# Selective state-space block joined with a quantised gated feed-forward branch

A Trainium2 kernel in raw Bass, and a series of changes to it. Each change is traced through the code, then its result is given.

The kernel handles two batches; in each, the 1024 channels of the state-space branch are scanned in two halves of four 128-channel blocks over 16 states. The sync queue loads weights and rows and stores the intermediate tiles, PE does projections, transposes and feed-forward matmuls into PSUM, ACT does exponentials, logarithms and tanh, DVE does scans, sums and gates, and Pool forms the scan inputs in `ub`. Softplus is built from |v|, exp, 1 + exp and log, with the tiles of `soft_tmp` as scratch. Feed-forward steps are interleaved with the scan, and a gated output is added to `x` at the end of each batch. Each engine has its own instruction stream, and semaphore counts, several of them with starting credits, order every shared tile.

## The inputs

The reference program's inputs, by name, type and shape:

~~~text
L0_attn_hidden_states: float32 [2, 1024, 512]
L0_attn_in_proj_w: float32 [512, 2048]
L0_attn_conv_w: float32 [1024, 4]
L0_attn_conv_b: float32 [1024]
L0_attn_x_proj_w: float32 [64, 1024]
L0_attn_dt_proj_w: float32 [1024, 32]
L0_attn_dt_bias: float32 [1024]
L0_attn_A_log: float32 [1024, 16]
L0_attn_D_param: float32 [1024]
L0_attn_out_proj_w: float32 [512, 1024]
L0_attn_dt_ln_w: float32 [32]
L0_attn_B_ln_w: float32 [16]
L0_attn_C_ln_w: float32 [16]
L0_ffn_gate_q: int32 [1376, 512]
L0_ffn_gate_scale: float32 [1376]
L0_ffn_gate_A: float32 [512, 32]
L0_ffn_gate_B: float32 [32, 1376]
L0_ffn_up_q: int32 [1376, 512]
L0_ffn_up_scale: float32 [1376]
L0_ffn_up_A: float32 [512, 32]
L0_ffn_up_B: float32 [32, 1376]
L0_ffn_down_q: int32 [512, 1376]
L0_ffn_down_scale: float32 [512]
L0_ffn_down_A: float32 [1376, 32]
L0_ffn_down_B: float32 [32, 512]
~~~

## The kernel

This version passes the check below. Parts that the changes do not touch are left out, as marked.

~~~python
from contextlib import ExitStack
import numpy as np
import concourse.bass as bass
from concourse import mybir
F32 = mybir.dt.float32
I32 = mybir.dt.int32
ALU = mybir.AluOpType
ACT = mybir.ActivationFunctionType
AX = mybir.AxisListType
P = 128
NB, L, H = 2, 1024, 512
D, NS, R, KC = 1024, 16, 32, 4
E = R + 2 * NS
I = 1376
IT = 11
IM = 126
HK, DB, TB = H // P, D // P, L // P
HALVES, DH = 2, DB // 2
CH = L // HALVES
JD = CH // P
LN_EPS, RMS_EPS = 1e-5, 1e-6
Q_ZERO, Q_STEP, LR_SCALE = 7.5, 0.005, 0.02
CW, CB, DTB, DP, AL = 0, KC, KC + 1, KC + 2, KC + 3
NCC = AL + NS
W_HALF = IT + DH
W_USES = DB + HALVES * W_HALF
FILL = 3
LATE = IT - FILL
STEPS = [("z", i, s) for i in range(DH) for s in range(2 * HK)] + [("d", j, s) for j in range(CH // P)
                                                                  for s in range(IT)]
QUARTERS = 4 * (NS - LATE)
REST = 6
def steps_of(p, h):
    steps = STEPS if h else STEPS[:-REST]
    return steps[len(steps) * p // QUARTERS:len(steps) * (p + 1) // QUARTERS]
def ends(p, h):
    done = []
    for kind, i, s in steps_of(p, h):
        if kind == "z" and s % HK == HK - 1:
            done.append(("z", i, s // HK))
        if kind == "d" and s == IT - 1:
            done.append(("d", i, 0))
    return done
SP_LATE = [("B", 9), ("Z", 0), ("B", 10), ("Z", 1), ("B", 11), ("z", 0, 0), ("Z", 2), ("z", 0, 1),
           ("B", 12), ("z", 1, 0), ("Z", 3), ("z", 1, 1), ("z", 2, 0), ("B", 13), ("z", 2, 1), ("z", 3, 0),
           ("B", 14), ("z", 3, 1), ("G", 0), ("w",), ("B", 15), ("d", 0, 0), ("d", 1, 0), ("W",), ("back",), ("G", 1),
           ("d", 2, 0), ("d", 3, 0)]
T_ACT = TB + 2
T_DVE = HALVES * NS * TB
YA = 6
YG = 3
YD = TB - YA
Y_ORDER = [2, 0, 3, 4, 5, 1, 6, 7]
def y_order(n):
    return list(range(TB)) if n == NS - 1 else Y_ORDER
def y_pos(n, tb):
    return y_order(n).index(tb)
TD_HALF = (NS - 1) * YD + TB
TC_HALF = (NS - 1) * YA
SCRATCH = 2048
LR_USES = 3 * IT
QD = 3
def prepared(m):
    return range(IT * m // (DB - 1), IT * (m + 1) // (DB - 1)) if m + 1 < DB else range(0)
A_USES = DB
M_HALF = 2 * IT + 2 * DH + JD
TH_TURNS = [DH // 2 + JD // 2, DH // 2 + JD // 2 - 1, DH // 2, DH // 2, 1]
M_USES = HALVES * M_HALF + TB
def build(nc, x, w_in, chan, w_x, w_dt, ln_w, w_out, gu_q, gu_s, dn_q, dn_s, lr_a, lr_b, out):
    ctx = ExitStack()
    with ctx:
        def sb(name, shape, dt=F32):
            return ctx.enter_context(nc.sbuf_tensor(name, shape, dt))
        def sem(name):
            return ctx.enter_context(nc.semaphore(name))
        w_gu = nc.dram_tensor("w_gu_scratch", [IT, P, 2 * HK * IM], F32).ap()
        ss_rows = nc.dram_tensor("ss_rows_scratch", [NB, E, L], F32).ap()
        z_rows = nc.dram_tensor("z_scratch", [NB, DB, P, L], F32).ap()
        g_rows = nc.dram_tensor("g_scratch", [NB, L, H], F32).ap()
# ... lines 80 to 116 left out
        WT = 2 * HK * IM
# ... lines 118 to 122 left out
        w_is = w_ts[:, :, 0:HK * P].rearrange("p t (k j) -> p t k j", k=HK)
        hc = cc[:, :, CW:CB + 1]
        negA = cc[:, :, AL:AL + NS]
        dt_slot = (DB + W_HALF + 1) % 2
        ssT1 = [w_ts[c * R:(c + 1) * R, dt_slot, 0:CH] for c in range(HALVES)]
        wdt1 = [w_ts[c * R:(c + 1) * R, dt_slot, CH:CH + DH * P] for c in range(HALVES)]
        yc_pairs = [yc[:, g, 0:2, :].rearrange("p a c -> p (a c)") for g in range(2)]
        psA = ctx.enter_context(nc.psum_tensor("psA", [P, 2, L], F32))
        psT = ctx.enter_context(nc.psum_tensor("psT", [P, 2, 512], F32))
        psM = ctx.enter_context(nc.psum_tensor("psM", [P, 2, 512], F32))
        s_past = sem("s_past")
        s_const = sem("s_const")
        s_fc = sem("s_fc")
# ... lines 136 to 194 left out
        s_fd = sem("s_fd")
        s_th = sem("s_th")
        s_ths = [sem(f"s_ths{t}") for t in range(5)]
        s_yb = sem("s_yb")
        s_ybr = sem("s_ybr")
        s_zl = sem("s_zl")
        s_y = sem("s_y")
        s_wo = sem("s_wo")
        s_xg = sem("s_xg")
        s_gl = sem("s_gl")
        s_sp = sem("s_sp")
        s_o = sem("s_o")
        s_out = sem("s_out")
        CREDITS = {
# ... lines 209 to 215 left out
        def t_use(b, j):
            return b * T_ACT + j
        def t_group(b, h, n, tb):
            return b * T_DVE + h * (NS * TB) + n * TB + tb
        def summed(b, h, n, tb):
            at = n * YD + tb if n < NS - 1 else (NS - 1) * YD + y_pos(n, tb)
            return (b * HALVES + h) * TD_HALF + at
        def by_dve(n, tb):
            return n == NS - 1 or tb < YD
        def ring(n, e):
            return (2 * n + e) % 3
        def copied(b, h, n, tb):
            return (b * HALVES + h) * TC_HALF + n * YA + tb - YD
        def gathered(b, h, n):
            return 16 * ((b * HALVES + h) * (NS - 2) + n)
        def a_use(b, j):
            return b * A_USES + j
        def w_use(b, off):
            return b * W_USES + off
        def landed(b, off):
            return b * (8 * W_USES) + 16 * (off // 2 + 1)
        def w_half(h, n):
            return DB + h * W_HALF + n
        def m_half(b, h, j):
            return b * M_USES + h * M_HALF + j
        def unit(b, h, n, i):
            return b * (HALVES * NS * DH) + h * NS * DH + n * DH + i
        def fg_use(b, h, n):
            return b * (HALVES * W_HALF) + h * W_HALF + n
        def m_late(b, h, kind, i, c):
            return m_half(b, h, 2 * IT + (2 * i + c if kind == "z" else 2 * DH + i))
        def th_done(b, h, kind, i, c):
            return (b * HALVES + h) * (IT + 2 * DH + JD) + IT + (2 * i + c if kind == "z" else 2 * DH + i) + 1
        def th_slot(h, kind, i, c):
            if kind == "d":
                return i % 2 if i + 1 < JD else 4
            if i % 2 == 0:
                return c
            off = w_half(h, IT + i)
            return 2 + (off + c) % 2
        def th_turn(kind, i):
            if kind == "d" and i + 1 == JD:
                return 0
            return i // 2 if kind == "z" else DH // 2 + i // 2
        def th_stored(b, h, t, n):
            return 16 * ((b * HALVES + h) * TH_TURNS[t] + n + 2)
        def soft_tmp(h, i):
            late = yc_pairs if h else [hb[:, DH, :], hb[:, DH + 3, :]]
            return dtx[:, i, :], ([ub[:, 0, :], ub[:, 1, :]] + late)[i]
        def log_tile(h, i):
            return psA[:, i, :] if i < 2 else soft_tmp(h, i)[1]
        def blk(b, h, i):
            return b * DB + h * DH + i
        def lr_bank(part):
            return psM[:, 1, :] if part == 0 else psT[:, part - 1, :]
        def b_loads(b, h, pair):
            return b * (16 * HALVES * NS // 2) + (16 * (h * NS // 2 + 1)) + pair * 16
        def give_credits(engine, name):
            for s, n in CREDITS[name]:
                engine.sem_inc(s, n)
        def after_wait(engine):
            engine.sem_inc(s_past, 1)
        block = ctx.enter_context(nc.Block())
        @block.sync
        def _(sp):
            give_credits(sp, "sync")
            def load_x(b):
                for c in range(HALVES):
                    sp.dma_start(yT[:, c * JD:(c + 1) * JD, :],
                                 x[b, c * CH:(c + 1) * CH, :].rearrange("(a p) h -> p a h", p=P)).then_inc(s_x[c], 16)
            def load_small():
                sp.dma_start(wx, w_x).then_inc(s_wx, 16)
                for c in range(HALVES):
                    sp.dma_start(wdt[c], w_dt[:, 0:DH * P]).then_inc(s_wdt, 16)
            def load_w_in(b, m):
                sp.wait_ge(s_wp, w_use(b, m) + 1)
                sp.dma_start(w_is[:, m % 2, :, :], w_in[m]).then_inc(s_w[m % 2], 16)
            def load_q(turn):
                t = turn % QD
                sp.wait_ge(s_deq, turn + 1)
                if turn % 2 == 0:
                    sp.dma_start(qs[t], gu_q[turn // 2]).then_inc(s_q[t], 16)
                else:
                    sp.dma_start(qs[t][0:IM, 0:H], dn_q[turn // 2]).then_inc(s_q[t], 16)
# ... lines 300 to 312 left out
            for b in range(NB):
# ... lines 314 to 320 left out
                def load_g(n, off, t):
                    sp.wait_ge(s_wp, w_use(b, off) + 1)
                    sp.dma_start(w_ts[:, t, 0:WT], w_gu[n]).then_inc(s_w[t], 16)
                if b == 0:
                    for t in range(QD):
                        sp.wait_ge(s_wst[t], 16 + 16 * len(range(t, IT, QD)))
                for t in range(2):
                    load_g(t, w_half(0, t), t)
                sp.wait_ge(s_bc, b + 1)
                sp.dma_start(ss_rows[b, R:R + NS, :], ssB).then_inc(s_bst, 16)
                sp.wait_ge(s_tact, t_use(b, TB + 2) + 2)
                for c in range(HALVES):
                    sp.dma_start(ss_rows[b, 0:R, c * CH:(c + 1) * CH], ssT[c]).then_inc(s_bst, 16)
                sp.wait_ge(s_bst, 48 * b + 48)
                after_wait(sp)
                for h in range(HALVES):
                    def load_b(n, t):
                        sp.wait_ge(s_u, unit(b, h, n, 0) + 4)
                        sp.dma_start(bn[:, t, :], ss_rows[b, bass.ds(n + R, 1), :].to_broadcast([P, L])).then_inc(s_B[t], 16)
                    def load_z(i):
                        off = w_half(h, IT + i)
                        sp.wait_ge(s_wp, w_use(b, off) + 1)
                        sp.dma_start(w_is[:, off % 2, :, :], w_in[DB + h * DH + i]).then_inc(s_w[off % 2], 16)
                    def store(kind, i, c):
                        t = th_slot(h, kind, i, c)
                        sp.wait_ge(s_mf, m_late(b, h, kind, i, c) + 3)
                        if kind == "z":
                            place = z_rows[b, h * DH + i, :, c * CH:(c + 1) * CH]
                        else:
                            place = g_rows[b, (h * JD + i) * P:(h * JD + i + 1) * P, :]
                        sp.dma_start(place, th_tiles[t]).then_inc(s_ths[t], 16)
                    load_b(0, 0)
                    for n in range(2, FILL):
                        load_g(n, w_half(h, n), w_half(h, n) % 2)
                    with sp.Fori(0, LATE // 2) as g:
                        for t in range(2):
                            load_g(2 * g + (FILL + t), 2 * g + (w_half(h, FILL) + t), (w_half(h, FILL) + t) % 2)
                            load_b(2 * g + (1 + t), 1 - t)
                    for what in SP_LATE:
# ... lines 360 to 363 left out
                        elif what[0] == "G":
                            if h + 1 < HALVES:
                                t = 2 + w_half(h + 1, what[1]) % 2
                                sp.wait_ge(s_ths[t], th_stored(b, h, t, DH // 2 - 1))
                                if what[1]:
                                    sp.wait_ge(s_dtp, blk(b, h + 1, DH))
                                load_g(what[1], w_half(h + 1, what[1]), w_half(h + 1, what[1]) % 2)
                        elif what[0] == "back":
                            sp.wait_ge(s_tfd, t_group(b, h, NS - 1, 0))
                            sp.wait_ge(s_yacc[0], gathered(b, h, NS - 2))
                            for t in range(4):
                                sp.wait_ge(s_ths[t], th_stored(b, h, t, DH // 2 - 1))
                            for i in range(DH):
                                sp.dma_start(hb[:, i, :], z_rows[b, h * DH + i]).then_inc(s_zl, 16)
                        elif what[0] == "w":
                            if h + 1 < HALVES:
                                sp.wait_ge(s_wp, w_use(b, w_half(h + 1, 1)) + 1)
                                sp.wait_ge(s_ths[2 + dt_slot], th_stored(b, h, 2 + dt_slot, DH // 2 - 1))
                                for c in range(HALVES):
                                    sp.dma_start(ssT1[c], ss_rows[b, 0:R, c * CH:(c + 1) * CH]).then_inc(s_wdt, 16)
                                    sp.dma_start(wdt1[c], w_dt[:, DH * P:]).then_inc(s_wdt, 16)
                        elif what[0] == "W":
                            if h + 1 == HALVES:
                                sp.wait_ge(s_a, unit(b, HALVES, 0, 0))
                                sp.wait_ge(s_yacc[0], gathered(b, h, NS - 2))
                                sp.dma_start(w_o, w_out).then_inc(s_wo, 16)
                        else:
                            store(*what)
                sp.wait_ge(s_u, unit(b, HALVES, 0, 0) + 8)
                for t in (0, 1, 4):
                    sp.wait_ge(s_ths[t], th_stored(b, HALVES - 1, t, TH_TURNS[t] - 1))
                sp.dma_start(gt, g_rows[b].rearrange("(a p) h -> p a h", p=P)).then_inc(s_gl, 16)
                sp.wait_ge(s_fd, b * TB + TB)
                sp.dma_start(xt, x[b].rearrange("(a p) h -> p a h", p=P)).then_inc(s_xg, 16)
                if b + 1 < NB:
                    sp.wait_ge(s_tfd, t_group(b, HALVES, 0, 0))
                    load_small()
                    sp.wait_ge(s_yb, blk(b, HALVES, 0))
                    load_x(b + 1)
                    load_w_in(b + 1, 0)
                    load_w_in(b + 1, 1)
                with sp.Fori(0, TB) as tb:
                    sp.wait_ge(s_o, b * TB + tb + 1)
                    sp.dma_start(out[b, bass.ts(tb, P), :], xt[:, tb, :]).then_inc(s_out, 16)
            sp.wait_ge(s_out, NB * TB * 16 + 16)
        @block.gpsimd
        def _(pool):
            give_credits(pool, "gpsimd")
            pool.memset(ident[:, :], 0.0).then_inc(s_ident, 1)
            pool.wait_ge(s_ident, 1)
            pool.affine_select(out=ident[:, :], in_=ident[:, :], compare_op=ALU.not_equal, fill=1.0,
                               base=0, pattern=[[-1, P]], channel_multiplier=1).then_inc(s_ident, 1)
            def layer_norm(b):
                for tb in range(TB):
                    if tb % JD == 0:
                        pool.wait_ge(s_nm, HALVES * b + tb // JD + 1)
                        after_wait(pool)
                    pool.tensor_scalar(yT[:, tb, :], yT[:, tb, :], rs[:, tb:tb + 1], nm[:, tb:tb + 1],
                                       ALU.mult, ALU.add).then_inc(s_xn, 1)
            layer_norm(0)
            for b in range(NB):
                for h in range(HALVES):
                    def input(n, t, i):
                        pool.wait_ge(s_scan, unit(b, h, n, i) + 1)
                        pool.tensor_tensor(ub[:, i % 2, :], dtx[:, i, :], bn[:, t, :], ALU.mult).then_inc(s_u, 1)
                    if h == 0:
                        k = blk(b, h, 1)
                        e, w = soft_tmp(h, 1)
                        pool.wait_ge(s_e, k + 1)
                        pool.wait_ge(s_e1, k)
                        pool.tensor_scalar(w, e, 1.0, None, ALU.add).then_inc(s_e1, 1)
                    pool.wait_ge(s_B[0], b_loads(b, h, 0))
                    for i in range(DH):
                        pool.wait_ge(s_dtx, blk(b, h, i) + 1)
                        input(0, 0, i)
                    def gather_y(n, e):
                        pool.wait_ge(s_tcp, copied(b, h, n, YD + e * YG + YG))
                        pool.wait_ge(s_yacc[e], gathered(b, h, n - 1))
                        pool.dma_start(yT[:, YD + e * YG:YD + e * YG + YG, :].rearrange("p a c -> p (a c)"),
                                       yc[:, ring(n, e), :, :].rearrange("p a c -> p (a c)"),
                                       accum_op=ALU.add).then_inc(s_yacc[e], 16)
                    for n in range(1, NS):
                        pool.wait_ge(s_B[n % 2], b_loads(b, h, n // 2))
                        for i in range(DH):
                            input(n, n % 2, i)
# ... lines 449 to 452 left out
                    gather_y(NS - 2, 1)
                pool.wait_ge(s_xg, 16 * b + 16)
                after_wait(pool)
                def add_x(tb):
                    pool.wait_ge(s_mf, m_half(b, HALVES, 0) + tb + 3)
                    pool.tensor_tensor(xt[:, tb, :], xt[:, tb, :], gt[:, tb, :], ALU.add).then_inc(s_o, 1)
                for tb in range(TB):
                    add_x(tb)
# ... lines 461 to 463 left out
        def _(act):
# ... lines 465 to 478 left out
            for b in range(NB):
                def start_conv(m):
                    act.wait_ge(s_wp, w_use(b, m) + 3)
                    act.wait_ge(s_xc, b * DB + m + 1)
                    act.activation(tmp[:, m % 2, :], psA[:, m % 2, :], ACT.Identity,
                                   bias=hc[:, m, KC:KC + 1], scale=hc[:, m, KC - 1:KC]).then_inc(s_acc, 1)
# ... lines 485 to 509 left out
                for h in range(HALVES):
                    def relu_abs(h, i):
                        k = blk(b, h, i)
                        e, w = soft_tmp(h, i)
                        v = psA[:, i % 2, :]
                        bias = cc[:, h * DH + i, DTB:DTB + 1]
                        act.wait_ge(s_dtp, k + 1)
                        if b and k % DB == 0:
                            act.wait_ge(s_o, b * TB)
                        act.activation(e, v, ACT.Abs, bias=bias).then_inc(s_abs, 1)
                        if h or i > 1:
                            if h == 0:
                                act.wait_ge(s_dtr, k)
                            act.activation(dt[:, i, :], v, ACT.Relu, bias=bias).then_inc(s_dtr, 1)
                    def exp_abs(h, i):
                        k = blk(b, h, i)
                        e, w = soft_tmp(h, i)
                        act.wait_ge(s_abs, k + 1)
                        act.activation(e, e, ACT.Exp, scale=-1.0).then_inc(s_e, 1)
                    def one_plus(h, i):
                        k = blk(b, h, i)
                        e, w = soft_tmp(h, i)
                        act.wait_ge(s_e, k + 1)
                        if h and i > 1:
                            act.wait_ge(s_yacc[3 - i], gathered(b, h - 1, NS - 5 + i))
                        if h == 0 and i == 2:
                            act.wait_ge(s_e1, k)
                        act.activation(w, e, ACT.Identity, bias=1.0).then_inc(s_e1, 1)
                    def log(h, i):
                        k = blk(b, h, i)
                        act.wait_ge(s_e1, k + 1)
                        if i > 1:
                            act.wait_ge(s_nd, k + 1)
                        act.activation(log_tile(h, i), soft_tmp(h, i)[1], ACT.Ln).then_inc(s_ln, 1)
                    def decay(n, i):
                        act.wait_ge(s_scan, unit(b, h, n, i) + 1)
                        act.activation(psA[:, i % 2, :], dt[:, i, :], ACT.Exp,
                                       scale=negA[:, h * DH + i, bass.ds(n, 1)]).then_inc(s_a, 1)
                    def tanh_gate(n, t):
                        act.wait_ge(s_fg, fg_use(b, h, n) + 1)
                        act.activation(th[0:IM, t, :], psM[0:IM, 0, :], ACT.Tanh, scale=0.5).then_inc(s_th, 1)
                    def scale_y(n, tb):
                        act.wait_ge(s_tfd, t_group(b, h, n, y_pos(n, tb)) + 1)
                        if n == 0:
                            if h:
                                act.wait_ge(s_yb, blk(b, h, 0))
                            to = yT[:, tb, :]
                        else:
                            e, a = divmod(tb - YD, YG)
                            if 2 * n + e == 3 and a == 0:
                                act.wait_ge(s_ths[4], th_stored(b, h, 4, -1))
                            if 2 * n + e > 4:
                                act.wait_ge(s_yacc[1 - e], gathered(b, h, (2 * n + e - 3) // 2))
                            to = yc[:, ring(n, e), a, :]
                        act.activation(to, psT[:, y_pos(n, tb) % 2, :], ACT.Copy,
                                       scale=ssm[:, tb, R + NS + n:R + NS + n + 1]).then_inc(s_tcp, 1)
                    def ahead(n):
                        tanh_gate(n, n % 2)
                    def tanh_late(h, kind, i, c):
                        t, bank = th_slot(h, kind, i, c), c if kind == "z" else i % 2
                        if kind == "d":
                            act.wait_ge(s_fd, b * TB + h * JD + i + 1)
                        elif c == 0:
                            act.wait_ge(s_fg, fg_use(b, h, IT + i) + 1)
                        else:
                            act.wait_ge(s_wp, w_use(b, w_half(h, IT + i)) + 3)
                        if kind == "z" and i == 0:
                            n = IT - 1 - (IT - 1 - c) % 2
                            act.wait_ge(s_mf, m_half(b, h, 2 * n + 1) + 3)
                        else:
                            act.wait_ge(s_ths[t], th_stored(b, h, t, th_turn(kind, i) - 1))
                            if t == 4:
                                act.wait_ge(s_yacc[1], gathered(b, h, NS - 3))
                        act.activation(th_tiles[t], psM[:, bank, :], ACT.Tanh, scale=0.5).then_inc(s_th, 1)
                    if h == 0:
                        for t in range(2):
                            act.wait_ge(s_ths[t], th_stored(b, h, t, -1))
                        for i in range(2):
                            relu_abs(0, i)
                        exp_abs(0, 0)
                        one_plus(0, 0)
                        exp_abs(0, 1)
                        for i in range(2, DH):
                            relu_abs(0, i)
                            exp_abs(0, i)
                            one_plus(0, i)
                        ahead(0)
                    act.wait_ge(s_dtr, blk(b, h, DH))
                    for i in range(DH):
                        log(h, i)
                    if h:
                        tanh_late(h - 1, "d", JD - 1, 0)
                        for t in range(2):
                            act.wait_ge(s_ths[t], th_stored(b, h, t, -1))
                        ahead(0)
                    for i in range(DH):
                        act.wait_ge(s_dt, blk(b, h, i) + 1)
                        decay(0, i)
                        if i == 1:
                            ahead(1)
                    ahead(2)
                    decay(1, 0)
                    for n in range(LATE):
                        for i in range(DH):
                            decay(n + 1 + (i + 1) // DH, (i + 1) % DH)
# ... lines 615 to 619 left out
                    for p in range(QUARTERS):
# ... lines 621 to 627 left out
                                scale_y(LATE + p // 4, tb)
                        i = p - (QUARTERS - DH - 1)
                        if h + 1 < HALVES and i >= 0:
                            if i < DH:
                                relu_abs(h + 1, i)
                            if i > 0:
                                exp_abs(h + 1, i - 1)
                                one_plus(h + 1, i - 1)
                    for what in ends(QUARTERS - 1, h):
                        tanh_late(h, *what)
                if b + 1 < NB:
                    layer_norm(b + 1)
        @block.tensor
        def _(pe):
            give_credits(pe, "tensor")
            def layer_norm(b, tb):
                pe.wait_ge(s_xn, b * TB + tb + 1)
                pe.wait_ge(s_tact, t_use(b, tb) + 1)
                for k in range(HK):
                    mm = pe.transpose(psT[:, tb % 2, k * P:(k + 1) * P], yT[:, tb, k * P:(k + 1) * P], ident[:, :])
                mm.then_inc(s_tfa, 1)
            def in_proj(t, dst, c):
                for k in range(HK):
                    mm = pe.matmul(psA[:, dst, c * 512:(c + 1) * 512], w_is[:, t, k, :],
                                   xnT[:, k, c * 512:(c + 1) * 512], start=(k == 0), stop=(k == HK - 1))
                return mm
            def low_rank(j):
                pe.wait_ge(s_lrr, 3 * j + 3)
                at = slice(j * IM, (j + 1) * IM)
                rows = slice(2 * R, 3 * R)
                pe.matmul(lr_bank(2)[0:IM, :], la[rows, at], lb[rows, 0:H], start=True, stop=True).then_inc(s_lr, 1)
                for k in range(HK):
                    for gu in range(2):
                        rows = slice(gu * R, (gu + 1) * R)
                        mm = pe.matmul(lr_bank(gu)[:, k * IM:(k + 1) * IM], la[rows, k * P:(k + 1) * P],
                                       lb[rows, at], start=True, stop=True)
                        if k == HK - 1:
                            mm.then_inc(s_lr, 1)
            def gate_up(b, h, n, t, q, land):
                gu = q // 2
                if q == 0:
                    pe.wait_ge(s_w[t], land)
                if q % 2 == 0:
                    pe.wait_ge(s_mf, m_half(b, h, 2 * n + gu) + 1)
                for k in range(2 * (q % 2), 2 * (q % 2) + 2):
                    at = (gu * HK + k) * IM
                    mm = pe.matmul(psM[0:IM, gu, :], w_ts[:, t, at:at + IM],
                                   xnT[:, k, h * CH:(h + 1) * CH], start=(k == 0), stop=(k == HK - 1))
                if q % 2 == 1:
                    mm.then_inc(s_fg if gu == 0 else s_wp, 1)
            pe.wait_ge(s_ident, 2)
            for tb in range(TB):
                layer_norm(0, tb)
            for b in range(NB):
                def x_part(m):
                    pe.wait_ge(s_w[m % 2], landed(b, m))
                    pe.wait_ge(s_af, a_use(b, m) + 1)
                    for c in range(HALVES):
                        if m == 0:
                            pe.wait_ge(s_tact, t_use(b, (c + 1) * JD) + 2)
                        mm = in_proj(m % 2, m % 2, c)
                    mm.then_inc(s_wp, 1)
                def x_proj(k):
                    pe.wait_ge(s_xc, b * DB + k + 3)
                    for c in range(2):
                        mm = pe.matmul(psM[c * E:(c + 1) * E, 0, :], wx[:, k, :], xc[:, k, c * CH:(c + 1) * CH],
                                       start=(k == 0), stop=(k == DB - 1))
                    return mm
# ... lines 696 to 727 left out
                def turn_b_rows():
                    pe.wait_ge(s_sn, 2 * b + 2)
                    for a in range(TB):
                        mm = pe.transpose(psT[0:NS, a // JD, a % JD * P:(a % JD + 1) * P], ssm[:, a, R:R + NS],
                                          ident[:, :])
                    mm.then_inc(s_bt, 1)
                for h in range(HALVES + 1):
# ... lines 735 to 747 left out
                    def turn_back(i):
                        pe.wait_ge(s_tdve, summed(b, h, 0, 0))
                        pe.wait_ge(s_ybr, blk(b, h - 1, i) + 1)
                        for tb in range(TB):
                            mm = pe.transpose(psT[:, tb // 4, tb % 4 * P:(tb % 4 + 1) * P],
                                              yT[:, tb, i * P:(i + 1) * P], ident[:, :])
                        mm.then_inc(s_yb, 1)
# ... lines 755 to 771 left out
                    def z_part(i, step):
# ... lines 773 to 780 left out
                        if k == HK - 1:
                            mm.then_inc(s_fg if c == 0 else s_wp, 1)
                    def down(h, j, k):
                        if k == 0:
                            pe.wait_ge(s_mf, m_late(b, h, "d", j, 0) + 1)
                        if k == IT - 1 and j == 0:
                            pe.wait_ge(s_mf, m_half(b, h, 2 * IT - 1) + 3)
                        mm = pe.matmul(psM[:, j % 2, :], hid[0:IM, k, j * P:(j + 1) * P], w_dn[0:IM, k, :],
                                       start=(k == 0), stop=(k == IT - 1))
                        if k == IT - 1:
                            mm.then_inc(s_fd, 1)
                    if h == HALVES:
                        break
                    def ahead(n):
                        for q in range(4):
                            gate_up(b, h, n, w_half(h, n) % 2, q, landed(b, w_half(h, n)))
# ... lines 797 to 800 left out
                        for i in range(2, DH):
                            dt_proj(0, i)
                        for q in range(1, 4):
                            gate_up(b, 0, 0, 0, q, landed(b, w_half(0, 0)))
                        pe.wait_ge(s_bc, b + 1)
                    else:
                        turn_back(0)
                        for kind, j, k in STEPS[-REST:]:
                            down(h - 1, j, k)
                        for i in range(1, DH):
                            turn_back(i)
                            gate_up(b, h, 0, w_half(h, 0) % 2, i - 1, landed(b, w_half(h, 0)))
                        gate_up(b, h, 0, w_half(h, 0) % 2, DH - 1, landed(b, w_half(h, 0)))
                    for n in range(1, FILL):
                        ahead(n)
                    for n in range(LATE):
                        for q in range(4):
                            turn(n, n % 2, Y_ORDER[2 * q])
                            turn(n, n % 2, Y_ORDER[2 * q + 1])
# ... lines 820 to 833 left out
                def out_part(tb, ks):
                    if ks[0] == 0:
                        pe.wait_ge(s_mf, m_half(b, HALVES, 0) + tb + 1)
                    for k in ks:
                        if tb == 0:
                            pe.wait_ge(s_y, b * DB + k + 2)
                        mm = pe.matmul(psM[:, tb % 2, :], xc[:, k, tb * P:(tb + 1) * P], w_o[:, k, :],
                                       start=(k == 0), stop=(k == DB - 1))
# ... lines 842 to 858 left out
        def _(dve):
            give_credits(dve, "vector")
            def stt(out, in0, scalar, in1, op0, op1):
                return dve.scalar_tensor_tensor(out=out, in0=in0, scalar=scalar, in1=in1, op0=op0, op1=op1)
# ... lines 863 to 870 left out
            def scale_shift(b, c):
                k, half = HALVES * b + c, slice(c * JD, (c + 1) * JD)
                dve.wait_ge(s_std, k + 1)
                dve.reciprocal(rs[:, half], rs[:, half]).then_inc(s_rstd, 1)
                dve.wait_ge(s_rstd, k + 1)
                stt(nm[:, half], mv[:, half, 0], -1.0, rs[:, half], ALU.mult, ALU.mult).then_inc(s_nm, 1)
            def dequantise(j):
                t, turn = j % QD, 2 * j
# ... lines 879 to 889 left out
                stt(w_dn[0:IM, j, :], qs[turn % QD][0:IM, 0:H], -Q_ZERO, scales[0:IM, 2 * IT * IM:], ALU.add,
                    ALU.mult).then_inc(s_deq, 1)
            def add_low_rank(j):
                dve.wait_ge(s_deq, 2 * j + 2 + QD)
                for gu in range(2):
                    w = wf[:, j % QD, gu * HK * IM:(gu + 1) * HK * IM]
                    dve.wait_ge(s_lr, 3 * j + gu + 2)
                    stt(w, lr_bank(gu)[:, 0:HK * IM], LR_SCALE, w, ALU.mult, ALU.add).then_inc(s_lrr, 1)
                w = w_dn[0:IM, j, :]
                stt(w, lr_bank(2)[0:IM, :], LR_SCALE, w, ALU.mult, ALU.add).then_inc(s_lrr, 1)
            psT_row = psT[:, :, :].rearrange("p a c -> p (a c)")
            for c in range(HALVES):
                statistics(0, c)
                scale_shift(0, c)
            dve.wait_ge(s_negA, 1)
            dve.tensor_scalar(negA, negA, -1.0, None, ALU.mult).then_inc(s_prep, 1)
            dve.wait_ge(s_fc, 64)
            dve.tensor_scalar(scales, scales, Q_STEP, None, ALU.mult).then_inc(s_scl, 1)
            dve.wait_ge(s_scl, 1)
            for b in range(NB):
# ... lines 910 to 944 left out
                for h in range(HALVES + 1):
                    def lost(h, i):
                        k = blk(b, h, i)
                        e, w = soft_tmp(h, i)
                        dve.wait_ge(s_e1, k + 1)
                        stt(e, w, -1.0, e, ALU.add, ALU.subtract).then_inc(s_nd, 1)
                        dve.wait_ge(s_nd, k + 1)
                        dve.wait_ge(s_dtr, k + 1)
                        dve.tensor_tensor(dt[:, i, :], dt[:, i, :], e, ALU.subtract).then_inc(s_rl, 1)
                    def relu(i):
                        k = blk(b, 0, i)
                        dve.wait_ge(s_abs, k + 1)
                        dve.tensor_scalar(dt[:, i, :], psA[:, i % 2, :], cc[:, i, DTB:DTB + 1], 0.0,
                                          ALU.add, ALU.max).then_inc(s_dtr, 1)
                    def drive(i):
                        k = blk(b, h, i)
                        dve.wait_ge(s_rl, k + 1)
                        dve.wait_ge(s_ln, k + 1)
                        dve.tensor_tensor(dt[:, i, :], log_tile(h, i), dt[:, i, :], ALU.add).then_inc(s_dt, 1)
                        dve.wait_ge(s_dt, k + 1)
                        dve.tensor_tensor(dtx[:, i, :], dt[:, i, :], xc[:, h * DH + i, :], ALU.mult).then_inc(s_dtx, 1)
                    def finish_y(i):
                        k, m = blk(b, h - 1, i), (h - 1) * DH + i
                        dve.wait_ge(s_yb, k + 1)
                        stt(xc[:, m, :], xc[:, m, :], cc[:, m, DP:DP + 1], psT_row, ALU.mult, ALU.add).then_inc(s_ybr, 1)
                        dve.wait_ge(s_zl, 16 * blk(b, h, 0))
                        dve.wait_ge(s_ybr, k + 2)
                        stt(xc[:, m, :], xc[:, m, :], 0.5, tmp[:, i, :], ALU.mult, ALU.mult).then_inc(s_y, 1)
                    def scan(n, t, i):
                        dve.wait_ge(s_a, unit(b, h, n, i) + 1)
                        dve.wait_ge(s_u, unit(b, h, n, i) + 9)
                        if i == 0 and n > 1:
                            dve.wait_ge(s_tfd, t_group(b, h, n - 1, 0))
                        dve.tensor_tensor_scan(hb[:, t * DH + i, :], psA[:, i % 2, :], ub[:, i % 2, :], 0.0,
                                               ALU.mult, ALU.add).then_inc(s_scan, 1)
                    def add_y(n, tb):
                        at = y_pos(n, tb)
                        dve.wait_ge(s_tfd, t_group(b, h, n, at) + 1)
                        if n > 0:
                            if tb < YD:
# ... lines 985 to 987 left out
                            stt(yT[:, tb, :], psT[:, at % 2, :], ssm[:, tb, R + NS + n:R + NS + n + 1], yT[:, tb, :],
                                ALU.mult, ALU.add).then_inc(s_tdve, 1)
                        else:
                            dve.tensor_scalar(yT[:, tb, :], psT[:, at % 2, :], ssm[:, tb, R + NS:R + NS + 1], None,
                                              ALU.mult).then_inc(s_tdve, 1)
                    def silu_gate(n, t):
                        dve.wait_ge(s_th, (b * HALVES + h) * (IT + 2 * DH + JD) + n + 1)
                        stt(th[0:IM, t, :], th[0:IM, t, :], 1.0, psM[0:IM, 0, :], ALU.add, ALU.mult).then_inc(s_mf, 1)
                    def hidden(n, t):
                        dve.wait_ge(s_wp, w_use(b, n + w_half(h, 0)) + 3)
                        dve.wait_ge(s_mf, m_half(b, h, 2 * n) + 3)
                        stt(hid[0:IM, n, :], th[0:IM, t, :], 0.5, psM[0:IM, 1, :], ALU.mult, ALU.mult).then_inc(s_mf, 1)
                    def silu_late(h, kind, i, c):
                        t, bank = th_slot(h, kind, i, c), c if kind == "z" else i % 2
                        dve.wait_ge(s_th, th_done(b, h, kind, i, c))
                        stt(th_tiles[t], th_tiles[t], 1.0, psM[:, bank, :], ALU.add, ALU.mult).then_inc(s_mf, 1)
# ... lines 1004 to 1038 left out
                        scan(0, 0, 3)
                        silu_gate(2, 0)
                    else:
                        finish_y(0)
                        lost(1, 3)
                        finish_y(1)
                        finish_y(2)
                        silu_late(0, "d", JD - 1, 0)
                        finish_y(3)
                        drive(0)
                        silu_gate(0, 0)
                        drive(1)
                        scan(0, 0, 0)
                        hidden(0, 0)
                        drive(2)
                        scan(0, 0, 1)
                        silu_gate(1, 1)
                        drive(3)
                        scan(0, 0, 2)
                        hidden(1, 1)
                        scan(0, 0, 3)
                        silu_gate(2, 0)
                    if h == 0:
                        dve.wait_ge(s_tfa, t_use(b, TB))
                    else:
                        dve.wait_ge(s_yb, blk(b, h, 0))
                    for n in range(LATE):
                        slot(n)
# ... lines 1067 to 1075 left out
                        if by_dve(n, y_order(n)[2 * q + 1]):
                            add_y(n, y_order(n)[2 * q + 1])
                        if p == 0:
                            hidden(IT - 1, (IT - 1) % 2)
                        if h + 1 < HALVES and n == NS - 1 and q > 0:
                            lost(h + 1, q - 1)
                    for what in ends(QUARTERS - 1, h):
                        silu_late(h, *what)
                dve.wait_ge(s_gl, 16 * b + 16)
                for tb in range(TB):
                    dve.wait_ge(s_sp, b * TB + tb + 1)
                    stt(gt[:, tb, :], psM[:, tb % 2, :], 0.5, gt[:, tb, :], ALU.mult, ALU.mult).then_inc(s_mf, 1)
                    if b + 1 < NB and tb == 2:
                        for c in range(HALVES):
# ... lines 1090 to 1093 left out
def kernel(**inputs):
    import concourse.bacc as bacc
    from concourse.bass_utils import run_bass_kernel_spmd
    def arr(name):
        return np.asarray(inputs[name])
    def pad(a, axis):
        width = [(0, 0)] * a.ndim
        width[axis] = (0, IT * IM - I)
        return np.pad(a, width)
    def wide(a):
        return np.pad(a, ((0, 0), (0, IT * IM - a.shape[1])))
    def per_channel(a):
        return a.reshape(DB, P, -1).transpose(1, 0, 2)
    def ffn_in(q):
        return pad(q, 0).reshape(IT, IM, HK, P).transpose(0, 3, 2, 1)
    A, F = "L0_attn_", "L0_ffn_"
# ... lines 1110 to 1127 left out
    args = [nc.dram_tensor(n, a.shape, mybir.dt.from_np(a.dtype), kind="ExternalInput").ap() for n, a in data.items()]
    args.append(nc.dram_tensor("out_dram", (NB, L, H), F32, kind="ExternalOutput").ap())
# ... lines 1130 to 1133 left out
~~~

## The check

Each version is built for the chip and then run in the instruction-level simulator with its race detector on. The run must end, and the outputs must be finite and agree with the reference within bounds. A version can fail by a data race (a PSUM bank conflict among them), a semaphore race, a deadlock, NaN or inf, wrong values, a read of memory that it has not written, or a refusal by the build. The simulator fills memory that was never written with NaN and refuses most reads of bytes that still belong to an earlier tile.

## Change 1, to the kernel above

~~~diff
--- before.py
+++ after.py
@@ -427,11 +427,11 @@
                         pool.wait_ge(s_scan, unit(b, h, n, i) + 1)
                         pool.tensor_tensor(ub[:, i % 2, :], dtx[:, i, :], bn[:, t, :], ALU.mult).then_inc(s_u, 1)
                     if h == 0:
-                        k = blk(b, h, 1)
-                        e, w = soft_tmp(h, 1)
-                        pool.wait_ge(s_e, k + 1)
-                        pool.wait_ge(s_e1, k)
-                        pool.tensor_scalar(w, e, 1.0, None, ALU.add).then_inc(s_e1, 1)
+                        for i in range(DH):
+                            k = blk(b, h, i)
+                            e, w = soft_tmp(h, i)
+                            pool.wait_ge(s_e, k + 1)
+                            pool.tensor_scalar(w, e, 1.0, None, ALU.add).then_inc(s_e1, 1)
                     pool.wait_ge(s_B[0], b_loads(b, h, 0))
                     for i in range(DH):
                         pool.wait_ge(s_dtx, blk(b, h, i) + 1)
@@ -526,14 +526,13 @@
                         e, w = soft_tmp(h, i)
                         act.wait_ge(s_abs, k + 1)
                         act.activation(e, e, ACT.Exp, scale=-1.0).then_inc(s_e, 1)
-                    def one_plus(h, i):
+                    def one_plus_exp(h, i):
                         k = blk(b, h, i)
                         e, w = soft_tmp(h, i)
+                        exp_abs(h, i)
                         act.wait_ge(s_e, k + 1)
-                        if h and i > 1:
+                        if i > 1:
                             act.wait_ge(s_yacc[3 - i], gathered(b, h - 1, NS - 5 + i))
-                        if h == 0 and i == 2:
-                            act.wait_ge(s_e1, k)
                         act.activation(w, e, ACT.Identity, bias=1.0).then_inc(s_e1, 1)
                     def log(h, i):
                         k = blk(b, h, i)
@@ -586,13 +585,11 @@
                             act.wait_ge(s_ths[t], th_stored(b, h, t, -1))
                         for i in range(2):
                             relu_abs(0, i)
-                        exp_abs(0, 0)
-                        one_plus(0, 0)
-                        exp_abs(0, 1)
+                        for i in range(2):
+                            exp_abs(0, i)
                         for i in range(2, DH):
                             relu_abs(0, i)
                             exp_abs(0, i)
-                            one_plus(0, i)
                         ahead(0)
                     act.wait_ge(s_dtr, blk(b, h, DH))
                     for i in range(DH):
@@ -631,8 +628,7 @@
                             if i < DH:
                                 relu_abs(h + 1, i)
                             if i > 0:
-                                exp_abs(h + 1, i - 1)
-                                one_plus(h + 1, i - 1)
+                                one_plus_exp(h + 1, i - 1)
                     for what in ends(QUARTERS - 1, h):
                         tanh_late(h, *what)
                 if b + 1 < NB:
@@ -654,8 +650,6 @@
             def low_rank(j):
                 pe.wait_ge(s_lrr, 3 * j + 3)
                 at = slice(j * IM, (j + 1) * IM)
-                rows = slice(2 * R, 3 * R)
-                pe.matmul(lr_bank(2)[0:IM, :], la[rows, at], lb[rows, 0:H], start=True, stop=True).then_inc(s_lr, 1)
                 for k in range(HK):
                     for gu in range(2):
                         rows = slice(gu * R, (gu + 1) * R)
@@ -663,6 +657,8 @@
                                        lb[rows, at], start=True, stop=True)
                         if k == HK - 1:
                             mm.then_inc(s_lr, 1)
+                rows = slice(2 * R, 3 * R)
+                pe.matmul(lr_bank(2)[0:IM, :], la[rows, at], lb[rows, 0:H], start=True, stop=True).then_inc(s_lr, 1)
             def gate_up(b, h, n, t, q, land):
                 gu = q // 2
                 if q == 0:
@@ -893,9 +889,10 @@
                 dve.wait_ge(s_deq, 2 * j + 2 + QD)
                 for gu in range(2):
                     w = wf[:, j % QD, gu * HK * IM:(gu + 1) * HK * IM]
-                    dve.wait_ge(s_lr, 3 * j + gu + 2)
+                    dve.wait_ge(s_lr, 3 * j + gu + 1)
                     stt(w, lr_bank(gu)[:, 0:HK * IM], LR_SCALE, w, ALU.mult, ALU.add).then_inc(s_lrr, 1)
                 w = w_dn[0:IM, j, :]
+                dve.wait_ge(s_lr, 3 * j + 3)
                 stt(w, lr_bank(2)[0:IM, :], LR_SCALE, w, ALU.mult, ALU.add).then_inc(s_lrr, 1)
             psT_row = psT[:, :, :].rearrange("p a c -> p (a c)")
             for c in range(HALVES):
~~~

The change gives Pool the 1 + exp step of all four half-0 blocks, merges `exp_abs` and `one_plus` for half 1, and moves the `lr_bank(2)` matmul last in `low_rank`. Two things are to be checked: whether earlier users of each `soft_tmp(0, i)` tile finish before Pool writes it, and whether each `s_lr` wait in `add_low_rank` covers the bank read next.

`soft_tmp(0, i)` makes `w` `ub[:, 0, :]`, `ub[:, 1, :]`, `hb[:, 4, :]` and `hb[:, 7, :]` in turn. Pool waits for `s_e` at `k + 1`, raised by ACT's Exp, and ACT's queue is strict FIFO, so each wait ACT passed earlier precedes Pool's write. For batch 1 these include `act.wait_ge(s_o, b * TB)`: eight `add_x` steps, each behind an `s_mf` increment that DVE issues after its scans and after `add_y` awaited `s_tfd` for state 15. The tiles are free by then. ACT's four half-0 Exps await no `s_e1`, so Pool supplies counts 1 to 4 for `log` without a circle.

`low_rank` now raises `s_lr` after bank 0's last matmul, after bank 1's, then after bank 2's. The Trainium skill, "PSUM — Partial Sum Buffer", states that matmuls complete in program order, so `3j + 1`, `3j + 2` and `3j + 3` mean banks 0, 1 and 2. `3 * j + gu + 1` and `3 * j + 3` are those counts. The banks are `psM[:, 1, :]`, `psT[:, 0, :]` and `psT[:, 1, :]`, so DVE reads one while PE fills another.

Verdict: it passes the check.

Result: the version passed the check.

## Change 2, on top of change 1

~~~diff
--- before.py
+++ after.py
@@ -43,7 +43,7 @@
     return done
 SP_LATE = [("B", 9), ("Z", 0), ("B", 10), ("Z", 1), ("B", 11), ("z", 0, 0), ("Z", 2), ("z", 0, 1),
            ("B", 12), ("z", 1, 0), ("Z", 3), ("z", 1, 1), ("z", 2, 0), ("B", 13), ("z", 2, 1), ("z", 3, 0),
-           ("B", 14), ("z", 3, 1), ("G", 0), ("w",), ("B", 15), ("d", 0, 0), ("d", 1, 0), ("W",), ("back",), ("G", 1),
+           ("B", 14), ("z", 3, 1), ("G", 0), ("w",), ("B", 15), ("d", 0, 0), ("d", 1, 0), ("B0",), ("b",), ("W",), ("back",), ("G", 1),
            ("d", 2, 0), ("d", 3, 0)]
 T_ACT = TB + 2
 T_DVE = HALVES * NS * TB
@@ -126,6 +126,7 @@
         dt_slot = (DB + W_HALF + 1) % 2
         ssT1 = [w_ts[c * R:(c + 1) * R, dt_slot, 0:CH] for c in range(HALVES)]
         wdt1 = [w_ts[c * R:(c + 1) * R, dt_slot, CH:CH + DH * P] for c in range(HALVES)]
+        z_first = [w_ts[:, 0, :], w_ts[:, 1, :], bn[:, 0, :], bn[:, 1, :]]
         yc_pairs = [yc[:, g, 0:2, :].rearrange("p a c -> p (a c)") for g in range(2)]
         psA = ctx.enter_context(nc.psum_tensor("psA", [P, 2, L], F32))
         psT = ctx.enter_context(nc.psum_tensor("psT", [P, 2, 512], F32))
@@ -198,6 +199,8 @@
         s_yb = sem("s_yb")
         s_ybr = sem("s_ybr")
         s_zl = sem("s_zl")
+        s_zw = sem("s_zw")
+        s_zb = sem("s_zb")
         s_y = sem("s_y")
         s_wo = sem("s_wo")
         s_xg = sem("s_xg")
@@ -349,7 +352,8 @@
                         else:
                             place = g_rows[b, (h * JD + i) * P:(h * JD + i + 1) * P, :]
                         sp.dma_start(place, th_tiles[t]).then_inc(s_ths[t], 16)
-                    load_b(0, 0)
+                    if h == 0:
+                        load_b(0, 0)
                     for n in range(2, FILL):
                         load_g(n, w_half(h, n), w_half(h, n) % 2)
                     with sp.Fori(0, LATE // 2) as g:
@@ -369,6 +373,8 @@
                                     sp.wait_ge(s_dtp, blk(b, h + 1, DH))
                                 load_g(what[1], w_half(h + 1, what[1]), w_half(h + 1, what[1]) % 2)
                         elif what[0] == "back":
+                            if h + 1 < HALVES:
+                                continue
                             sp.wait_ge(s_tfd, t_group(b, h, NS - 1, 0))
                             sp.wait_ge(s_yacc[0], gathered(b, h, NS - 2))
                             for t in range(4):
@@ -382,6 +388,20 @@
                                 for c in range(HALVES):
                                     sp.dma_start(ssT1[c], ss_rows[b, 0:R, c * CH:(c + 1) * CH]).then_inc(s_wdt, 16)
                                     sp.dma_start(wdt1[c], w_dt[:, DH * P:]).then_inc(s_wdt, 16)
+                            else:
+                                for t in range(2):
+                                    sp.wait_ge(s_wp, w_use(b + 1, t) + 1)
+                                    sp.wait_ge(s_ths[2 + t], th_stored(b, h, 2 + t, DH // 2 - 1))
+                                    sp.dma_start(z_first[t], z_rows[b, t]).then_inc(s_zw, 16)
+                        elif what[0] == "B0":
+                            if h + 1 < HALVES:
+                                sp.wait_ge(s_u, unit(b, h + 1, 0, 0) + 4)
+                                sp.dma_start(bn[:, 0, :], ss_rows[b, R:R + 1, :].to_broadcast([P, L])).then_inc(s_B[0], 16)
+                        elif what[0] == "b":
+                            if h + 1 == HALVES:
+                                for t in range(2):
+                                    sp.wait_ge(s_u, unit(b, HALVES, 0, 0) + 4 + 4 * t)
+                                    sp.dma_start(z_first[2 + t], z_rows[b, 2 + t]).then_inc(s_zb, 16)
                         elif what[0] == "W":
                             if h + 1 == HALVES:
                                 sp.wait_ge(s_a, unit(b, HALVES, 0, 0))
@@ -400,6 +420,7 @@
                     load_small()
                     sp.wait_ge(s_yb, blk(b, HALVES, 0))
                     load_x(b + 1)
+                    sp.wait_ge(s_y, blk(b, 1, 0) + 1)
                     load_w_in(b + 1, 0)
                     load_w_in(b + 1, 1)
                 with sp.Fori(0, TB) as tb:
@@ -594,15 +615,15 @@
                     act.wait_ge(s_dtr, blk(b, h, DH))
                     for i in range(DH):
                         log(h, i)
-                    if h:
-                        tanh_late(h - 1, "d", JD - 1, 0)
-                        for t in range(2):
-                            act.wait_ge(s_ths[t], th_stored(b, h, t, -1))
-                        ahead(0)
                     for i in range(DH):
                         act.wait_ge(s_dt, blk(b, h, i) + 1)
                         decay(0, i)
-                        if i == 1:
+                        if i == 1 and h:
+                            tanh_late(h - 1, "d", JD - 1, 0)
+                            for t in range(2):
+                                act.wait_ge(s_ths[t], th_stored(b, h, t, -1))
+                            ahead(0)
+                        if i == 1 + h:
                             ahead(1)
                     ahead(2)
                     decay(1, 0)
@@ -800,13 +821,11 @@
                             gate_up(b, 0, 0, 0, q, landed(b, w_half(0, 0)))
                         pe.wait_ge(s_bc, b + 1)
                     else:
-                        turn_back(0)
-                        for kind, j, k in STEPS[-REST:]:
-                            down(h - 1, j, k)
-                        for i in range(1, DH):
+                        for i in range(DH):
                             turn_back(i)
-                            gate_up(b, h, 0, w_half(h, 0) % 2, i - 1, landed(b, w_half(h, 0)))
-                        gate_up(b, h, 0, w_half(h, 0) % 2, DH - 1, landed(b, w_half(h, 0)))
+                            for kind, j, k in STEPS[len(STEPS) - REST:][2 * i:2 * i + 2]:
+                                down(h - 1, j, k)
+                        ahead(0)
                     for n in range(1, FILL):
                         ahead(n)
                     for n in range(LATE):
~~~

The change sends half 0's z rows to `z_first` instead of `hb`, loads half 1's first `bn` row early, and reorders half 1's opening on PE and ACT. Two things are to be checked: whether `s_zl` still reaches the count `finish_y` awaits in half 1, and whether `tanh_late` runs without needing a `drive` that DVE places after `silu_late`.

Each pass through `("back",)` issues four loads of 16 on `s_zl`, and `finish_y` awaits `16 * blk(b, h, 0)`, which is 64 in half 1 of batch 0. With `continue` for `h + 1 < HALVES`, half 0 adds nothing; the `z_first` transfers raise `s_zw` and `s_zb`. The first 64 must come from half 1's `("back",)`. Before it the sync queue must finish half 0's `("d", 3, 0)`, whose `store` awaits `s_mf` at 33 + 3 = 36. Use 33 is `silu_late(0, "d", JD - 1, 0)`, which DVE issues after `finish_y(0)`. DVE stands in `finish_y(0)` at `s_zl`, the sync queue at that store, and the circle is closed.

`tanh_late` now follows `decay(0, 1)`, which needs `drive(1)`. DVE places `drive(1)` behind `silu_late`, which awaits the `s_th` of `tanh_late`: a second circle. It is not the first met, because ACT stops earlier, at `log(1, 3)`, awaiting `s_nd` at 8 from `lost(1, 3)`, which also sits behind `finish_y(0)`.

Verdict: it deadlocks.

Result: the version deadlocked.

~~~text
DeadlockException: Deadlock detected!
simulate(): machine quiescent with 30 timeline(s) still parked — deadlock:
  core 0 I-1011: parked on SemWait { wait: SyncWait { sync_type: semaphore, id: 163, ant_name: Some("s_dtx"), wait_mode: sem_ge_imm, wait_value: Some(5), wait_reg: None }, receive_overhead_ns: 8 }
  core 0 I-2382: parked on SemWait { wait: SyncWait { sync_type: semaphore, id: 160, ant_name: Some("s_nd"), wait_mode: sem_ge_imm, wait_value: Some(8), wait_reg: None }, receive_overhead_ns: 8 }
  core 0 I-2384: parked on DeviceAcquire { device: Engine { engine: Activation, component: WAIT_STAGE }, role: OTHER, parts: DeviceParts { mask: 65535, mode: 0 } }
[cut]
~~~

## Change 3, on top of change 1

~~~diff
--- before.py
+++ after.py
@@ -427,11 +427,11 @@
                         pool.wait_ge(s_scan, unit(b, h, n, i) + 1)
                         pool.tensor_tensor(ub[:, i % 2, :], dtx[:, i, :], bn[:, t, :], ALU.mult).then_inc(s_u, 1)
                     if h == 0:
-                        for i in range(DH):
-                            k = blk(b, h, i)
-                            e, w = soft_tmp(h, i)
-                            pool.wait_ge(s_e, k + 1)
-                            pool.tensor_scalar(w, e, 1.0, None, ALU.add).then_inc(s_e1, 1)
+                        k = blk(b, h, 1)
+                        e, w = soft_tmp(h, 1)
+                        pool.wait_ge(s_e, k + 1)
+                        pool.wait_ge(s_e1, k)
+                        pool.tensor_scalar(w, e, 1.0, None, ALU.add).then_inc(s_e1, 1)
                     pool.wait_ge(s_B[0], b_loads(b, h, 0))
                     for i in range(DH):
                         pool.wait_ge(s_dtx, blk(b, h, i) + 1)
~~~

The change makes Pool compute 1 + exp in half 0 for block 1 alone, after a wait on `s_e1`, instead of for all four blocks. Two things are to be checked: whether some instruction raises `s_e1` to the `k` that Pool awaits, and whether the `w` tiles of blocks 0, 2 and 3 are written before `log` and `lost` read them.

Two lines raise `s_e1`: Pool's `tensor_scalar` in half 0 and the last line of ACT's `one_plus_exp`. In the version it starts from, block k has the (k + 1)-th increment and `log` awaits `k + 1`, so the count begins at zero. For batch 0, `k = blk(b, h, 1)` is 1, and Pool stops at `pool.wait_ge(s_e1, k)` before its only half-0 increment. ACT opens half 0 with `relu_abs`, `exp_abs` and `ahead(0)`, none of which raises `s_e1`; it calls `one_plus_exp(h + 1, i - 1)` in the loop over `QUARTERS`, after all four `log(0, i)`. `log(0, 0)` awaits `s_e1` at 1. Pool waits for a count only ACT could give, ACT's increment lies behind a count only Pool could give, and `lost(0, 0)` on DVE waits for the same 1.

The removed loop was the writer of `w` for blocks 0, 2 and 3, that is `ub[:, 0, :]`, `hb[:, 4, :]` and `hb[:, 7, :]`. That is a second fault, but `log` and `lost` wait on `s_e1` before reading `w`, so the engines stop before any such read.

Verdict: it deadlocks.

Result: the version deadlocked.

~~~text
DeadlockException: Deadlock detected!
simulate(): machine quiescent with 41 timeline(s) still parked — deadlock:
  core 0 I-10489: parked on SemWait { wait: SyncWait { sync_type: semaphore, id: 135, ant_name: Some("s_wp"), wait_mode: sem_ge_reg, wait_value: None, wait_reg: Some("SP_tmp_154") }, receive_overhead_ns: 0 }
  core 0 I-1881: parked on SemWait { wait: SyncWait { sync_type: semaphore, id: 158, ant_name: Some("s_e1"), wait_mode: sem_ge_imm, wait_value: Some(1), wait_reg: None }, receive_overhead_ns: 8 }
  core 0 I-1883: parked on DeviceAcquire { device: Engine { engine: Activation, component: WAIT_STAGE }, role: OTHER, parts: DeviceParts { mask: 65535, mode: 0 } }
  core 0 I-1885: parked on DeviceAcquire { device: Engine { engine: Activation, component: WAIT_STAGE }, role: OTHER, parts: DeviceParts { mask: 65535, mode: 0 } }
[cut]
~~~
